# A change to a kernel

A Trainium2 kernel in Tile for eight cores. Each change is traced through the code before it is run; then its result is given, and at the end why.

## The inputs

The reference program's inputs, by name, type and shape, before any split over the cores:

~~~text
x: bfloat16 [8, 512, 32, 32]
L0_conv_norm_w: bfloat16 [512]
L0_conv_norm_b: bfloat16 [512]
L0_conv_qkv_w: bfloat16 [1536, 512]
L0_conv_qkv_b: bfloat16 [1536]
L0_conv_proj_w: bfloat16 [512, 512]
L0_conv_proj_b: bfloat16 [512]
L1_conv_gn_gamma: bfloat16 [512]
L1_conv_gn_beta: bfloat16 [512]
L1_conv_wq: bfloat16 [512, 512]
L1_conv_bq: bfloat16 [512]
L1_conv_wk: bfloat16 [512, 512]
L1_conv_bk: bfloat16 [512]
L1_conv_wv: bfloat16 [512, 512]
L1_conv_bv: bfloat16 [512]
L1_conv_wo: bfloat16 [512, 512]
L1_conv_bo: bfloat16 [512]
~~~

## The kernel

This version passes the check below.

~~~python
import math
from concourse import mybir
from concourse.libnrt import PhysicalAddress, get_dma_mask_from_physical, logical_to_physical_core_id
AF = mybir.ActivationFunctionType
ALU = mybir.AluOpType
BF = mybir.dt.bfloat16
F32 = mybir.dt.float32
AX = mybir.AxisListType
C = 512
N = 1024
CT = 4
NH = 8
HD = 64
MT = N // 128
def input_shard_spec():
    return {"x": (("core_a", "core_b", "hbm"), None, None, None)}
def _select(nc, t, ncol, base, step, mult, op, fill):
    nc.gpsimd.affine_select(
        out=t, in_=t, compare_op=op, fill=fill, base=base, pattern=[[step, ncol]], channel_multiplier=mult
    )
def kernel(tc, ins, outs):
    nc = tc.nc
    out = outs[0]
    x_d = ins["x"][0].rearrange("(t p) h w -> p t (h w)", p=128)
    outv = out.rearrange("b (t p) h w -> b p t (h w)", p=128)
    mm = nc.tensor.matmul
    V, A, G, S = nc.vector, nc.scalar, nc.gpsimd, nc.sync
    keep = tc.sbuf_pool(name="keep", bufs=1)
    psum = tc.psum_pool(name="psum", bufs=1)
    with keep as kp, psum as pp:
        def ring(dt=F32, shape=(128, 2, 512)):
            return pp.tile(list(shape), dt, name="r", tag="r", bufs=3)
        def small():
            return pp.tile([128, 16], F32, name="oS", tag=("oA", "oB")[next(tog) % 2], bufs=1)
        tog = iter(range(100000))
        x = kp.tile([128, CT, N], BF, name="x")
        y = kp.tile([128, CT, N], BF, name="y")
        kk = kp.tile([128, CT, N], BF, name="kk")
        vv = kp.tile([128, MT, C], BF, name="vv")
        yz = kp.tile([128, CT, N], BF, name="yz")
        AT = kp.tile([128, CT, C], BF, name="AT")
        WovT = kp.tile([128, CT, C], BF, name="WovT")
        wpT = kp.tile([128, CT, C], BF, name="wpT")
        vnames = [
            ("L0_conv_norm_w", 4), ("L0_conv_norm_b", 4), ("L0_conv_qkv_b", 12), ("L0_conv_proj_b", 4),
            ("L1_conv_gn_gamma", 4), ("L1_conv_gn_beta", 4), ("L1_conv_bq", 4), ("L1_conv_bv", 4), ("L1_conv_bo", 4),
        ]
        nv = sum(n for _, n in vnames)
        vraw = kp.tile([nv, 128], BF, name="vraw")
        vec = kp.tile([128, nv], BF, name="vec")
        vecf = kp.tile([128, nv], F32, name="vecf")
        ident = kp.tile([128, 128], BF, name="ident")
        grp = kp.tile([128, 128], F32, name="grp")
        ones = kp.tile([128, 128], BF, name="ones")
        onesf = kp.tile([128, 128], F32, name="onesf")
        def sm(name, shape, dt=F32):
            return kp.tile([128] + list(shape), dt, name=name)
        offs = {}
        o = 0
        for nm, n in vnames:
            offs[nm] = o
            o += n
        def col(nm, t, n=1, f=True):
            return (vecf if f else vec)[:, offs[nm] + t:offs[nm] + t + n]
        with tc.sbuf_pool(name="l0", bufs=1) as lp, tc.manual_schedule(engines={mybir.EngineType.PE}):
            h = lp.tile([128, CT, N], BF, name="h")
            q = lp.tile([128, CT, N], BF, name="q")
            k = lp.tile([128, CT, N], BF, name="k")
            va = lp.tile([128, MT, NH, HD + 1], BF, name="va")
            wT = lp.tile([128, CT, 3 * C], BF, name="wT")
            wk = lp.tile([128, CT, C], BF, name="wk")
            wq = lp.tile([128, CT, C], BF, name="wq")
            wv = lp.tile([128, CT, C], BF, name="wv")
            woT = lp.tile([128, CT, C], BF, name="woT")
            wqT = lp.tile([128, CT, C], BF, name="wqT")
            wvT = lp.tile([128, CT, C], BF, name="wvT")
            wk_d = ins["L1_conv_wk"].rearrange("(t p) c -> p t c", p=128)
            wq_d = ins["L1_conv_wq"].rearrange("(t p) c -> p t c", p=128)
            S.dma_start(out=wk[:, 0:2, :], in_=wk_d[:, 0:2, :])
            S.dma_start(out=wq[:, 0:2, :], in_=wq_d[:, 0:2, :])
            A.dma_start(out=wk[:, 2:4, :], in_=wk_d[:, 2:4, :])
            A.dma_start(out=wq[:, 2:4, :], in_=wq_d[:, 2:4, :])
            for t in range(CT):
                S.dma_start(out=x[:, t, :], in_=x_d[:, t, :])
            for nm, n in vnames:
                G.dma_start(out=vraw[offs[nm]:offs[nm] + n, :], in_=ins[nm].rearrange("(t p) -> t p", p=128))
            wqkv = ins["L0_conv_qkv_w"]
            for part in range(3):
                for t in range(CT):
                    S.dma_start_transpose(
                        out=wT[:, t, part * C:(part + 1) * C],
                        in_=wqkv[part * C:(part + 1) * C, t * 128:(t + 1) * 128],
                    )
            S.dma_start(out=wv[:], in_=ins["L1_conv_wv"].rearrange("(t p) c -> p t c", p=128))
            for nm, dst in (("L1_conv_wo", woT), ("L0_conv_proj_w", wpT), ("L1_conv_wq", wqT), ("L1_conv_wv", wvT)):
                for t in range(CT):
                    S.dma_start_transpose(out=dst[:, t, :], in_=ins[nm][:, t * 128:(t + 1) * 128])
            G.memset(ident[:], 1.0)
            _select(nc, ident[:], 128, 0, -1, 1, ALU.is_equal, 0.0)
            G.memset(grp[:], 1.0 / 16.0)
            for g in range(8):
                sl = grp[:, g * 16:(g + 1) * 16]
                _select(nc, sl, 16, -16 * g, 0, 1, ALU.is_ge, 0.0)
                _select(nc, sl, 16, 16 * g + 15, 0, -1, ALU.is_ge, 0.0)
            G.memset(ones[:], 1.0)
            G.memset(onesf[:], 1.0)
            G.memset(va[:, :, :, HD:HD + 1], 1.0)
            mhalf = kp.tile([128, 8], F32, name="mhalf")
            G.memset(mhalf[:], -0.5)
            psa = [ring(), ring()]
            for ot in range(CT):
                for ct in range(CT):
                    mm(psa[ct // 2][:, ct % 2, :], lhsT=wk[:, ot, ct * 128:(ct + 1) * 128], rhs=wq[:, ot, :], start=ot == 0, stop=ot == CT - 1)
            pt = pp.tile([128, nv], BF, name="pt", tag="oA", bufs=1)
            nc.tensor.transpose(pt[:], vraw[:], ident[0:nv, 0:nv])
            V.tensor_copy(vec[:], pt[:])
            V.tensor_copy(vecf[:], pt[:])
            for ct in range(CT):
                A.activation(AT[:, ct, :], psa[ct // 2][:, ct % 2, :], AF.Copy, scale=col("L1_conv_gn_gamma", ct))
            st3 = sm("st3", [CT, 3])
            for t in range(CT):
                bs = lp.tile([128, 2, 6], F32, name="bs", bufs=4)
                for j in range(2):
                    V.bn_stats(bs[:, j, :], x[:, t, j * 512:(j + 1) * 512])
                V.bn_aggr(st3[:, t, 0:2], bs[:].rearrange("p a b -> p (a b)"))
                V.tensor_tensor(st3[:, t, 2:3], st3[:, t, 0:1], st3[:, t, 0:1], ALU.mult)
            pg = small()
            mm(pg[:, 0:12], lhsT=grp[:], rhs=st3[:].rearrange("p a b -> p (a b)"), start=True, stop=True)
            gm = sm("gm", [CT, 3])
            V.tensor_copy(gm[:].rearrange("p a b -> p (a b)"), pg[:, 0:12])
            var = sm("var", [CT])
            V.tensor_tensor(var[:], gm[:, :, 0], gm[:, :, 0], ALU.mult)
            V.tensor_tensor(var[:], gm[:, :, 2], var[:], ALU.subtract)
            V.tensor_tensor(var[:], gm[:, :, 1], var[:], ALU.add)
            V.tensor_scalar(var[:], var[:], 0.0, 1e-5, ALU.max, ALU.add)
            rs = sm("rs", [CT])
            G.tensor_tensor(rs[:], var[:], mhalf[:, 0:CT], ALU.pow)
            sc = sm("sc", [CT])
            sh = sm("sh", [CT])
            V.tensor_tensor(sc[:], rs[:], col("L0_conv_norm_w", 0, 4), ALU.mult)
            V.tensor_tensor(sh[:], gm[:, :, 0], sc[:], ALU.mult)
            V.tensor_tensor(sh[:], col("L0_conv_norm_b", 0, 4), sh[:], ALU.subtract)
            for t in range(CT):
                V.tensor_scalar(h[:, t, :], x[:, t, :], sc[:, t:t + 1], sh[:, t:t + 1], ALU.mult, ALU.add)
            def proj_qk(items):
                ps = ring()
                for i, (is_k, t, ch) in enumerate(items):
                    base = C if is_k else 0
                    for c in range(CT):
                        mm(ps[:, i, :], lhsT=wT[:, c, base + t * 128:base + (t + 1) * 128], rhs=h[:, c, ch * 512:(ch + 1) * 512], start=c == 0, stop=c == CT - 1)
                    if is_k:
                        V.tensor_copy(k[:, t, ch * 512:(ch + 1) * 512], ps[:, i, :])
                    else:
                        V.tensor_scalar(q[:, t, ch * 512:(ch + 1) * 512], ps[:, i, :], col("L0_conv_qkv_b", t), None, ALU.add)
            def proj_v(ms):
                ps = ring()
                for i, m in enumerate(ms):
                    for c in range(CT):
                        mm(ps[:, i, :], lhsT=h[:, c, m * 128:(m + 1) * 128], rhs=wT[:, c, 2 * C:3 * C], start=c == 0, stop=c == CT - 1)
                    V.tensor_copy(va[:, m, :, 0:HD], ps[:, i, :].rearrange("p (a b) -> p a b", b=HD))
            def wov(cts):
                ps = ring()
                for i, ct in enumerate(cts):
                    for ot in range(CT):
                        mm(ps[:, i, :], lhsT=wv[:, ot, ct * 128:(ct + 1) * 128], rhs=woT[:, ot, :], start=ot == 0, stop=ot == CT - 1)
                    V.tensor_scalar(WovT[:, ct, :], ps[:, i, :], col("L1_conv_gn_gamma", ct), None, ALU.mult)
            gb = sm("gb", [CT, 2], BF)
            eq = sm("eq", [CT, 2], BF)
            ev = sm("ev", [CT, 2], BF)
            wu = sm("wu", [CT, 2], BF)
            zz = sm("zz", [CT, 2])
            pbm = sm("pbm", [CT])
            m0 = sm("m0", [1])
            msum = sm("msum", [1])
            def vec_a():
                V.tensor_reduce(msum[:], gm[:, :, 0], AX.X, ALU.add)
                ps = ring()
                mm(ps[:, 0, 0:1], lhsT=onesf[:], rhs=msum[:], start=True, stop=True)
                V.tensor_scalar(m0[:], ps[:, 0, 0:1], 1.0 / C, None, ALU.mult)
                for ct in range(CT):
                    for c in range(CT):
                        mm(ps[:, 1, ct:ct + 1], lhsT=wpT[:, c, ct * 128:(ct + 1) * 128], rhs=col("L0_conv_qkv_b", 8 + c, 1, False), start=(ct == 0 and c == 0), stop=c == CT - 1, skip_group_check=True)
                V.tensor_tensor(pbm[:], ps[:, 1, 0:4], col("L0_conv_proj_b", 0, 4), ALU.add)
                V.tensor_scalar(pbm[:], pbm[:], m0[:], None, ALU.subtract)
            def vec_b():
                V.tensor_copy(gb[:, :, 0], col("L1_conv_gn_gamma", 0, 4, False))
                V.tensor_copy(gb[:, :, 1], col("L1_conv_gn_beta", 0, 4, False))
                ps = ring()
                for i, (dst, wt_, bn) in enumerate(((eq, wqT, "L1_conv_bq"), (ev, wvT, "L1_conv_bv"))):
                    for ot in range(CT):
                        for c in range(CT):
                            mm(ps[:, i, ot * 2:ot * 2 + 2], lhsT=wt_[:, c, ot * 128:(ot + 1) * 128], rhs=gb[:, c, :], start=(c == 0 and ot == 0), stop=c == CT - 1, skip_group_check=True)
                    V.tensor_copy(dst[:, :, 0], ps[:, i, 0:8:2])
                    V.tensor_tensor(dst[:, :, 1], ps[:, i, 1:8:2], col(bn, 0, 4), ALU.add)
            def vec_c():
                ps = ring()
                for i, (wt_, e) in enumerate(((wk, eq), (woT, ev))):
                    for ct in range(CT):
                        for ot in range(CT):
                            mm(ps[:, i, ct * 2:ct * 2 + 2], lhsT=wt_[:, ot, ct * 128:(ct + 1) * 128], rhs=e[:, ot, :], start=(ct == 0 and ot == 0), stop=ot == CT - 1, skip_group_check=True)
                V.tensor_tensor(wu[:], ps[:, 0, 0:8].rearrange("p (a b) -> p a b", b=2), col("L1_conv_gn_gamma", 0, 4).unsqueeze(2).to_broadcast([128, CT, 2]), ALU.mult)
                V.tensor_copy(zz[:].rearrange("p a b -> p (a b)"), ps[:, 1, 0:8])
            on = {}
            oT = {}
            acc = {}
            def qk2(half, p, g):
                pes = []
                ss = [ring(), ring()]
                for i in range(2):
                    m = 2 * g + i
                    for hh in range(2):
                        r = slice(hh * 64, hh * 64 + 64)
                        mm(ss[i][:, hh, :], lhsT=k[r, p, m * 128:(m + 1) * 128], rhs=q[r, p, half * 512:(half + 1) * 512], start=True, stop=True)
                for i in range(2):
                    pe = lp.tile([128, 2, 512], BF, name="pe", bufs=6)
                    A.activation(pe[:], ss[i][:], AF.Exp, scale=1.0 / math.sqrt(HD))
                    pes.append(pe)
                return pes
            def pv2(half, p, g, pes):
                if g == 0:
                    acc[0] = pp.tile([128, 4, HD + 1], F32, name="oA", tag="oA", bufs=1)
                    acc[1] = pp.tile([128, 4, HD + 1], F32, name="oB", tag="oB", bufs=1)
                for i in range(2):
                    m = 2 * g + i
                    for hh in range(2):
                        for nt in range(4):
                            mm(acc[hh][:, nt, :], lhsT=pes[i][:, hh, nt * 128:(nt + 1) * 128], rhs=va[:, m, 2 * p + hh, :],
                               start=(m == 0 and nt == 0), stop=m == MT - 1, skip_group_check=True)
                if g == 3:
                    for hh in range(2):
                        rc = lp.tile([128, 4], F32, name="rc", bufs=4)
                        V.reciprocal(rc[:], acc[hh][:, :, HD])
                        V.tensor_tensor(
                            on[half][:, :, (2 * p + hh) * HD:(2 * p + hh + 1) * HD], acc[hh][:, :, 0:HD],
                            rc[:].unsqueeze(2).to_broadcast([128, 4, HD]), ALU.mult)
            def otr(half, ps_):
                pt = ring(BF, (128, 2, 1024))
                for i, p in enumerate(ps_):
                    for nt in range(4):
                        nc.tensor.transpose(pt[:, i, nt * 128:(nt + 1) * 128], on[half][:, nt, p * 128:(p + 1) * 128], ident[:])
                    V.tensor_copy(oT[half][:, p, :], pt[:, i, 0:512])
            ysum = sm("ysum", [8])
            ysq = sm("ysq", [8])
            def proj_o(half, ts):
                ps = ring()
                for j, t in enumerate(ts):
                    for c in range(CT):
                        mm(ps[:, j, :], lhsT=wpT[:, c, t * 128:(t + 1) * 128], rhs=oT[half][:, c, :], start=c == 0, stop=c == CT - 1)
                    sl = slice(half * 512, (half + 1) * 512)
                    i = half * 4 + t
                    V.scalar_tensor_tensor(y[:, t, sl], ps[:, j, :], pbm[:, t:t + 1], x[:, t, sl], ALU.add, ALU.add, accum_out=ysum[:, i:i + 1])
                    jk = lp.tile([128, 512], BF, name="jk", bufs=2)
                    A.activation(jk[:], y[:, t, sl], AF.Square, accum_out=ysq[:, i:i + 1])
            def l1_k(half, ts):
                sl = slice(half * 512, (half + 1) * 512)
                ps = ring()
                for j, t in enumerate(ts):
                    for c in range(CT):
                        mm(ps[:, j, :], lhsT=AT[:, c, t * 128:(t + 1) * 128], rhs=y[:, c, sl], start=c == 0, stop=c == CT - 1)
                    V.tensor_scalar(kk[:, t, sl], ps[:, j, :], col("L1_conv_gn_gamma", t), None, ALU.mult)
            def l1_v(jts):
                ps = ring()
                for j, jt in enumerate(jts):
                    for c in range(CT):
                        mm(ps[:, j, :], lhsT=y[:, c, jt * 128:(jt + 1) * 128], rhs=WovT[:, c, :], start=c == 0, stop=c == CT - 1)
                A.copy(vv[:, jts[0]:jts[1] + 1, :], ps[:])
            proj_qk([(True, 0, 0), (False, 0, 0)])
            proj_qk([(True, 0, 1)])
            proj_v([0, 1])
            fill = {
                (0, 0, 0): [lambda: proj_v([2, 3])],
                (0, 0, 1): [lambda: proj_v([4, 5])],
                (0, 0, 2): [lambda: proj_v([6, 7]), lambda: proj_qk([(True, 1, 0), (False, 1, 0)])],
                (0, 0, 3): [lambda: proj_qk([(True, 1, 1)])],
                (0, 1, 0): [lambda: proj_qk([(True, 2, 0)])],
                (0, 1, 1): [lambda: proj_qk([(False, 2, 0), (True, 2, 1)])],
                (0, 1, 2): [lambda: proj_qk([(True, 3, 0)])],
                (0, 1, 3): [lambda: proj_qk([(False, 3, 0), (True, 3, 1)])],
                (0, 2, 0): [lambda: proj_qk([(False, 0, 1)])],
                (0, 2, 1): [lambda: proj_qk([(False, 1, 1)])],
                (0, 2, 2): [lambda: proj_qk([(False, 2, 1)])],
                (0, 2, 3): [lambda: proj_qk([(False, 3, 1)])],
                (0, 3, 0): [vec_a, lambda: wov([0])],
                (0, 3, 1): [vec_b, lambda: wov([1])],
                (0, 3, 2): [vec_c, lambda: wov([2])],
                (0, 3, 3): [lambda: wov([3])],
                (1, 0, 1): [lambda: otr(0, [0, 1]), lambda: otr(0, [2, 3])],
                (1, 0, 2): [lambda: proj_o(0, [0])],
                (1, 0, 3): [lambda: proj_o(0, [1])],
                (1, 1, 0): [lambda: proj_o(0, [2])],
                (1, 1, 1): [lambda: proj_o(0, [3])],
                (1, 1, 3): [lambda: l1_k(0, [0])],
                (1, 2, 0): [lambda: l1_k(0, [1])],
                (1, 2, 1): [lambda: l1_k(0, [2])],
                (1, 2, 2): [lambda: l1_k(0, [3])],
                (1, 3, 1): [lambda: otr(1, [0, 1])],
            }
            seq = [(hf, p, g) for hf in range(2) for p in range(4) for g in range(4)]
            prev = None
            for hf in range(2):
                on[hf] = lp.tile([128, 4, C], BF, name="on", bufs=2)
                oT[hf] = lp.tile([128, CT, 512], BF, name="oT", bufs=2)
            for st in seq:
                pes = qk2(*st)
                if prev is not None:
                    pv2(*prev[0], prev[1])
                for f in fill.get(st, []):
                    f()
                prev = (st, pes)
            pv2(*prev[0], prev[1])
            l1_v([0, 1])
            otr(1, [2, 3])
            l1_v([2, 3])
            proj_o(1, [0, 1])
            proj_o(1, [2, 3])
            l1_k(1, [0, 1])
            l1_k(1, [2, 3])
            s2 = sm("s2", [2])
            V.tensor_reduce(s2[:, 0:1], ysum[:], AX.X, ALU.add)
            V.tensor_reduce(s2[:, 1:2], ysq[:], AX.X, ALU.add)
            ps = small()
            mm(ps[:, 0:2], lhsT=onesf[:], rhs=s2[:], start=True, stop=True)
            tot = sm("tot", [2])
            V.tensor_scalar(tot[:], ps[:, 0:2], 1.0 / (C * N), None, ALU.mult)
            l1_v([4, 5])
            l1_v([6, 7])
            v1 = sm("v1", [1])
            V.tensor_tensor(v1[:], tot[:, 0:1], tot[:, 0:1], ALU.mult)
            V.tensor_tensor(v1[:], tot[:, 1:2], v1[:], ALU.subtract)
            V.tensor_scalar(v1[:], v1[:], 0.0, 1e-5, ALU.max, ALU.add)
            rstd = sm("rstd", [1])
            G.tensor_tensor(rstd[:], v1[:], mhalf[:, 0:1], ALU.pow)
            rsc = sm("rsc", [1])
            V.tensor_scalar(rsc[:], rstd[:], 1.0 / math.sqrt(C), None, ALU.mult)
            esc = sm("esc", [1])
            V.tensor_tensor(esc[:], rstd[:], rsc[:], ALU.mult)
            nmr = sm("nmr", [1])
            V.tensor_scalar(nmr[:], tot[:, 0:1], rstd[:], -1.0, ALU.mult, ALU.mult)
            ps = small()
            for jt in range(MT):
                for c in range(CT):
                    mm(ps[:, jt * 2:jt * 2 + 2], lhsT=y[:, c, jt * 128:(jt + 1) * 128], rhs=wu[:, c, :], start=(jt == 0 and c == 0), stop=c == CT - 1, skip_group_check=True)
            kd = sm("kd", [16])
            V.tensor_copy(kd[:], ps[:])
            kb = sm("kb", [MT])
            V.scalar_tensor_tensor(kb[:], kd[:, 0:16:2], nmr[:], kd[:, 1:16:2], ALU.mult, ALU.add)
            V.tensor_scalar(kb[:], kb[:], rsc[:], None, ALU.mult)
            zc = sm("zc", [CT])
            V.scalar_tensor_tensor(zc[:], zz[:, :, 0], nmr[:], zz[:, :, 1], ALU.mult, ALU.add)
            V.scalar_tensor_tensor(zc[:], zc[:], m0[:], col("L1_conv_bo", 0, 4), ALU.add, ALU.add)
            for t in range(CT):
                V.tensor_scalar(yz[:, t, :], y[:, t, :], zc[:, t:t + 1], None, ALU.add)
        WS = [384, 384, 256]
        GR = [2, 2, 1]
        P, SP = mybir.EngineType.Pool, mybir.EngineType.SP
        with tc.sbuf_pool(name="l1", bufs=1, reuse_waits="tile") as lp, tc.manual_schedule(engines={mybir.EngineType.PE}):
            pieces = []
            i0 = 0
            for ch, W in enumerate(WS):
                for t0 in range(0, CT, GR[ch]):
                    pieces.append((ch, i0, W, t0, GR[ch]))
                i0 += W
            res = [lp.tile([128, g, W], BF, name=f"res{i}") for i, (ch, i0, W, t0, g) in enumerate(pieces)]
            every = [lp.tile([128, 8, g * W], BF, name=f"every{i}") for i, (ch, i0, W, t0, g) in enumerate(pieces)]
            rank0 = [list(range(8))]
            p1 = {}
            pa = {}
            R = {}
            def qk(ch):
                W = WS[ch]
                isl = slice(sum(WS[:ch]), sum(WS[:ch]) + W)
                p1[ch] = lp.tile([128, MT, W], BF, name="p1", bufs=2)
                pa[ch] = lp.tile([128, W], F32, name="pa", bufs=2)
                for g in range(4):
                    s = ring()
                    for i in range(2):
                        jt = 2 * g + i
                        for c in range(CT):
                            mm(s[:, i, 0:W], lhsT=kk[:, c, jt * 128:(jt + 1) * 128], rhs=y[:, c, isl], start=c == 0, stop=c == CT - 1)
                    for i in range(2):
                        jt = 2 * g + i
                        A.activation(p1[ch][:, jt, :], s[:, i, 0:W], AF.Exp, scale=esc[:], bias=kb[:, jt:jt + 1])
                        if jt == 1:
                            V.tensor_tensor(pa[ch][:], p1[ch][:, 0, :], p1[ch][:, 1, :], ALU.add)
                        elif jt > 1:
                            V.tensor_tensor(pa[ch][:], pa[ch][:], p1[ch][:, jt, :], ALU.add)
            def denom(ch):
                W = WS[ch]
                accb = lp.tile([128, W], BF, name="accb", bufs=2)
                V.tensor_copy(accb[:], pa[ch][:])
                R[ch] = lp.tile([128, W], F32, name="R", bufs=2)
                ps = pp.tile([128, 16], F32, name="oS", tag="oA", bufs=1)
                for it in range(W // 128):
                    mm(ps[:, it:it + 1], lhsT=accb[:, it * 128:(it + 1) * 128], rhs=ones[:, 0:1], start=it == 0, stop=True, skip_group_check=True)
                rc = lp.tile([128, 4], F32, name="rc1", bufs=2)
                V.reciprocal(rc[:, 0:W // 128], ps[:, 0:W // 128])
                V.tensor_scalar(rc[:, 0:W // 128], rc[:, 0:W // 128], rstd[:], None, ALU.mult)
                dg = lp.tile([128, 4, 128], BF, name="dg", bufs=2)
                for it in range(W // 128):
                    V.tensor_scalar(dg[:, it, :], ident[:], rc[:, it:it + 1], None, ALU.mult)
                return dg
            def bcast(ch, dg):
                W = WS[ch]
                psr = pp.tile([128, 512], F32, name="oR", tag="oB", bufs=1)
                mm(psr[:, 0:W], lhsT=ones[:], rhs=dg[:].rearrange("p a b -> p (a b)")[:, 0:W], start=True, stop=True)
                A.copy(R[ch][:], psr[:, 0:W])
            def pv(ch, ts):
                W = WS[ch]
                i0 = sum(WS[:ch])
                ps = ring()
                for i, t in enumerate(ts):
                    for jt in range(MT):
                        mm(ps[:, i, 0:W], lhsT=vv[:, jt, t * 128:(t + 1) * 128], rhs=p1[ch][:, jt, :], start=jt == 0, stop=jt == MT - 1)
                return ps
            def fin(ch, ps, ts):
                W = WS[ch]
                i0 = sum(WS[:ch])
                for i, t in enumerate(ts):
                    tm = lp.tile([128, W], BF, name="tm", bufs=4)
                    V.tensor_tensor(tm[:], ps[:, i, 0:W], R[ch][:], ALU.mult)
                    j = next(n for n, pc in enumerate(pieces) if pc[0] == ch and pc[3] <= t < pc[3] + pc[4])
                    V.tensor_tensor(res[j][:, t - pieces[j][3], :], tm[:], yz[:, t, i0:i0 + W], ALU.add)
            with tc.collective(replica_groups=rank0, shared_outs=[e[:] for e in every], sems=len(pieces)) as cc:
                def send(j):
                    ch, i0, W, t0, g = pieces[j]
                    for arm in tc.SwitchCoreId([P, SP], n=128):
                        rank = arm.logical % 8
                        if rank:
                            dst = PhysicalAddress.from_phys(logical_to_physical_core_id(arm.logical - rank, arm.node_id_4, trn_type="TRN2"))
                            mask = get_dma_mask_from_physical(arm.pa.phys, dst.phys)
                            engs = [e for e in range(16) if mask >> e & 1][-8:]
                            cc.remote_dma(every[j][:, rank, :], res[j][:].rearrange("p a b -> p (a b)"), remote_sem=cc.sems[j], pid=dst.pnc, routing_id=dst.rid, dma_engine_mask=sum(1 << e for e in engs))
                        else:
                            if j == 0:
                                cc.wait_entry_barrier(synchronizes=[e[:] for e in every])
                            cc.wait_inc(cc.sems[j], 56, acquire=[every[j][:]])
                            for b in range(8):
                                src = res[j][:] if b == 0 else every[j][:, b].rearrange("p (t w) -> p t w", t=g)
                                S.dma_start(out=outv[b][:, t0:t0 + g, i0:i0 + W], in_=src)
                qk(0)
                for ch in range(len(WS)):
                    if ch + 1 < len(WS):
                        qk(ch + 1)
                    dg = denom(ch)
                    ps = pv(ch, [0, 1])
                    bcast(ch, dg)
                    fin(ch, ps, [0, 1])
                    ps = pv(ch, [2, 3])
                    fin(ch, ps, [2, 3])
                    for j, pc in enumerate(pieces):
                        if pc[0] == ch:
                            send(j)
~~~

## The check

Each version is built for the chip and then run in the instruction-level simulator with its race detector on. The run must end, and the outputs must be finite and agree with the reference within bounds. A version can fail by a data race, a semaphore race, a deadlock, NaN or inf, wrong values, a read of memory that it has not written, or a refusal by the build. The simulator fills memory that was never written with NaN and refuses most reads of bytes that still belong to an earlier tile. Tile gives a tile its slot at its first write; tiles of one tag take their slots in the order in which the code first writes them, while other ready work may be reordered; a deadlock over slots is found when the kernel is built.

## Change 1, to the kernel above

~~~diff
--- before.py
+++ after.py
@@ -76,16 +76,16 @@
             wvT = lp.tile([128, CT, C], BF, name="wvT")
             wk_d = ins["L1_conv_wk"].rearrange("(t p) c -> p t c", p=128)
             wq_d = ins["L1_conv_wq"].rearrange("(t p) c -> p t c", p=128)
-            S.dma_start(out=wk[:, 0:2, :], in_=wk_d[:, 0:2, :])
-            S.dma_start(out=wq[:, 0:2, :], in_=wq_d[:, 0:2, :])
-            A.dma_start(out=wk[:, 2:4, :], in_=wk_d[:, 2:4, :])
-            A.dma_start(out=wq[:, 2:4, :], in_=wq_d[:, 2:4, :])
             for t in range(CT):
-                S.dma_start(out=x[:, t, :], in_=x_d[:, t, :])
+                (S, A)[t % 2].dma_start(out=x[:, t, :], in_=x_d[:, t, :])
             for nm, n in vnames:
                 G.dma_start(out=vraw[offs[nm]:offs[nm] + n, :], in_=ins[nm].rearrange("(t p) -> t p", p=128))
+            S.dma_start(out=wk[:, 0:2, :], in_=wk_d[:, 0:2, :])
+            A.dma_start(out=wq[:, 0:2, :], in_=wq_d[:, 0:2, :])
+            S.dma_start(out=wk[:, 2:4, :], in_=wk_d[:, 2:4, :])
+            A.dma_start(out=wq[:, 2:4, :], in_=wq_d[:, 2:4, :])
             wqkv = ins["L0_conv_qkv_w"]
-            for part in range(3):
+            for part in (1, 0, 2):
                 for t in range(CT):
                     S.dma_start_transpose(
                         out=wT[:, t, part * C:(part + 1) * C],
@@ -117,20 +117,25 @@
             V.tensor_copy(vecf[:], pt[:])
             for ct in range(CT):
                 A.activation(AT[:, ct, :], psa[ct // 2][:, ct % 2, :], AF.Copy, scale=col("L1_conv_gn_gamma", ct))
-            st3 = sm("st3", [CT, 3])
-            for t in range(CT):
+            st2 = sm("st2", [CT, 2])
+            for t in (0, 2, 3):
                 bs = lp.tile([128, 2, 6], F32, name="bs", bufs=4)
                 for j in range(2):
                     V.bn_stats(bs[:, j, :], x[:, t, j * 512:(j + 1) * 512])
-                V.bn_aggr(st3[:, t, 0:2], bs[:].rearrange("p a b -> p (a b)"))
-                V.tensor_tensor(st3[:, t, 2:3], st3[:, t, 0:1], st3[:, t, 0:1], ALU.mult)
+                ag = lp.tile([128, 2], F32, name="ag", bufs=4)
+                V.bn_aggr(ag[:], bs[:].rearrange("p a b -> p (a b)"))
+                V.tensor_copy(st2[:, t, 0:1], ag[:, 0:1])
+                V.scalar_tensor_tensor(st2[:, t, 1:2], ag[:, 0:1], ag[:, 0:1], ag[:, 1:2], ALU.mult, ALU.add)
+            jx = lp.tile([128, N], BF, name="jx", bufs=2)
+            A.activation(jx[:], x[:, 1, :], AF.Copy, scale=1.0 / N, accum_out=st2[:, 1, 0:1])
+            jx = lp.tile([128, N], BF, name="jx", bufs=2)
+            A.activation(jx[:], x[:, 1, :], AF.Square, scale=1.0 / math.sqrt(N), accum_out=st2[:, 1, 1:2])
             pg = small()
-            mm(pg[:, 0:12], lhsT=grp[:], rhs=st3[:].rearrange("p a b -> p (a b)"), start=True, stop=True)
-            gm = sm("gm", [CT, 3])
-            V.tensor_copy(gm[:].rearrange("p a b -> p (a b)"), pg[:, 0:12])
+            mm(pg[:, 0:8], lhsT=grp[:], rhs=st2[:].rearrange("p a b -> p (a b)"), start=True, stop=True)
+            gm = sm("gm", [CT, 2])
+            V.tensor_copy(gm[:].rearrange("p a b -> p (a b)"), pg[:, 0:8])
             var = sm("var", [CT])
-            V.tensor_tensor(var[:], gm[:, :, 0], gm[:, :, 0], ALU.mult)
-            V.tensor_tensor(var[:], gm[:, :, 2], var[:], ALU.subtract)
+            V.scalar_tensor_tensor(var[:], gm[:, :, 0], -1.0, gm[:, :, 0], ALU.mult, ALU.mult)
             V.tensor_tensor(var[:], gm[:, :, 1], var[:], ALU.add)
             V.tensor_scalar(var[:], var[:], 0.0, 1e-5, ALU.max, ALU.add)
             rs = sm("rs", [CT])
@@ -142,28 +147,32 @@
             V.tensor_tensor(sh[:], col("L0_conv_norm_b", 0, 4), sh[:], ALU.subtract)
             for t in range(CT):
                 V.tensor_scalar(h[:, t, :], x[:, t, :], sc[:, t:t + 1], sh[:, t:t + 1], ALU.mult, ALU.add)
-            def proj_qk(items):
+            def u_qk(is_k, t, ch):
+                def f(ps):
+                    base = C if is_k else 0
+                    for c in range(CT):
+                        mm(ps, lhsT=wT[:, c, base + t * 128:base + (t + 1) * 128], rhs=h[:, c, ch * 512:(ch + 1) * 512], start=c == 0, stop=c == CT - 1)
+                    if is_k:
+                        V.tensor_copy(k[:, t, ch * 512:(ch + 1) * 512], ps)
+                    else:
+                        V.tensor_scalar(q[:, t, ch * 512:(ch + 1) * 512], ps, col("L0_conv_qkv_b", t), None, ALU.add)
+                return f
+            def u_v(m):
+                def f(ps):
+                    for c in range(CT):
+                        mm(ps, lhsT=h[:, c, m * 128:(m + 1) * 128], rhs=wT[:, c, 2 * C:3 * C], start=c == 0, stop=c == CT - 1)
+                    V.tensor_copy(va[:, m, :, 0:HD], ps.rearrange("p (a b) -> p a b", b=HD))
+                return f
+            def u_wov(ct):
+                def f(ps):
+                    for ot in range(CT):
+                        mm(ps, lhsT=wv[:, ot, ct * 128:(ct + 1) * 128], rhs=woT[:, ot, :], start=ot == 0, stop=ot == CT - 1)
+                    V.tensor_scalar(WovT[:, ct, :], ps, col("L1_conv_gn_gamma", ct), None, ALU.mult)
+                return f
+            def run(*units):
                 ps = ring()
-                for i, (is_k, t, ch) in enumerate(items):
-                    base = C if is_k else 0
-                    for c in range(CT):
-                        mm(ps[:, i, :], lhsT=wT[:, c, base + t * 128:base + (t + 1) * 128], rhs=h[:, c, ch * 512:(ch + 1) * 512], start=c == 0, stop=c == CT - 1)
-                    if is_k:
-                        V.tensor_copy(k[:, t, ch * 512:(ch + 1) * 512], ps[:, i, :])
-                    else:
-                        V.tensor_scalar(q[:, t, ch * 512:(ch + 1) * 512], ps[:, i, :], col("L0_conv_qkv_b", t), None, ALU.add)
-            def proj_v(ms):
-                ps = ring()
-                for i, m in enumerate(ms):
-                    for c in range(CT):
-                        mm(ps[:, i, :], lhsT=h[:, c, m * 128:(m + 1) * 128], rhs=wT[:, c, 2 * C:3 * C], start=c == 0, stop=c == CT - 1)
-                    V.tensor_copy(va[:, m, :, 0:HD], ps[:, i, :].rearrange("p (a b) -> p a b", b=HD))
-            def wov(cts):
-                ps = ring()
-                for i, ct in enumerate(cts):
-                    for ot in range(CT):
-                        mm(ps[:, i, :], lhsT=wv[:, ot, ct * 128:(ct + 1) * 128], rhs=woT[:, ot, :], start=ot == 0, stop=ot == CT - 1)
-                    V.tensor_scalar(WovT[:, ct, :], ps[:, i, :], col("L1_conv_gn_gamma", ct), None, ALU.mult)
+                for i, u in enumerate(units):
+                    u(ps[:, i, :])
             gb = sm("gb", [CT, 2], BF)
             eq = sm("eq", [CT, 2], BF)
             ev = sm("ev", [CT, 2], BF)
@@ -241,59 +250,67 @@
                     V.tensor_copy(oT[half][:, p, :], pt[:, i, 0:512])
             ysum = sm("ysum", [8])
             ysq = sm("ysq", [8])
-            def proj_o(half, ts):
-                ps = ring()
-                for j, t in enumerate(ts):
-                    for c in range(CT):
-                        mm(ps[:, j, :], lhsT=wpT[:, c, t * 128:(t + 1) * 128], rhs=oT[half][:, c, :], start=c == 0, stop=c == CT - 1)
+            def u_po(half, t):
+                def f(ps):
+                    for c in range(CT):
+                        mm(ps, lhsT=wpT[:, c, t * 128:(t + 1) * 128], rhs=oT[half][:, c, :], start=c == 0, stop=c == CT - 1)
                     sl = slice(half * 512, (half + 1) * 512)
                     i = half * 4 + t
-                    V.scalar_tensor_tensor(y[:, t, sl], ps[:, j, :], pbm[:, t:t + 1], x[:, t, sl], ALU.add, ALU.add, accum_out=ysum[:, i:i + 1])
+                    V.scalar_tensor_tensor(y[:, t, sl], ps, pbm[:, t:t + 1], x[:, t, sl], ALU.add, ALU.add, accum_out=ysum[:, i:i + 1])
                     jk = lp.tile([128, 512], BF, name="jk", bufs=2)
                     A.activation(jk[:], y[:, t, sl], AF.Square, accum_out=ysq[:, i:i + 1])
-            def l1_k(half, ts):
-                sl = slice(half * 512, (half + 1) * 512)
-                ps = ring()
-                for j, t in enumerate(ts):
-                    for c in range(CT):
-                        mm(ps[:, j, :], lhsT=AT[:, c, t * 128:(t + 1) * 128], rhs=y[:, c, sl], start=c == 0, stop=c == CT - 1)
-                    V.tensor_scalar(kk[:, t, sl], ps[:, j, :], col("L1_conv_gn_gamma", t), None, ALU.mult)
-            def l1_v(jts):
-                ps = ring()
-                for j, jt in enumerate(jts):
-                    for c in range(CT):
-                        mm(ps[:, j, :], lhsT=y[:, c, jt * 128:(jt + 1) * 128], rhs=WovT[:, c, :], start=c == 0, stop=c == CT - 1)
-                A.copy(vv[:, jts[0]:jts[1] + 1, :], ps[:])
-            proj_qk([(True, 0, 0), (False, 0, 0)])
-            proj_qk([(True, 0, 1)])
-            proj_v([0, 1])
+                return f
+            def u_lk(half, t, act=False):
+                def f(ps):
+                    sl = slice(half * 512, (half + 1) * 512)
+                    for c in range(CT):
+                        mm(ps, lhsT=AT[:, c, t * 128:(t + 1) * 128], rhs=y[:, c, sl], start=c == 0, stop=c == CT - 1)
+                    if act:
+                        A.activation(kk[:, t, sl], ps, AF.Copy, scale=col("L1_conv_gn_gamma", t))
+                    else:
+                        V.tensor_scalar(kk[:, t, sl], ps, col("L1_conv_gn_gamma", t), None, ALU.mult)
+                return f
+            def u_lv(jt):
+                def f(ps):
+                    for c in range(CT):
+                        mm(ps, lhsT=y[:, c, jt * 128:(jt + 1) * 128], rhs=WovT[:, c, :], start=c == 0, stop=c == CT - 1)
+                    A.copy(vv[:, jt, :], ps)
+                return f
+            def U(*units):
+                return lambda: run(*units)
+            run(u_qk(True, 0, 0), u_qk(False, 0, 0))
             fill = {
-                (0, 0, 0): [lambda: proj_v([2, 3])],
-                (0, 0, 1): [lambda: proj_v([4, 5])],
-                (0, 0, 2): [lambda: proj_v([6, 7]), lambda: proj_qk([(True, 1, 0), (False, 1, 0)])],
-                (0, 0, 3): [lambda: proj_qk([(True, 1, 1)])],
-                (0, 1, 0): [lambda: proj_qk([(True, 2, 0)])],
-                (0, 1, 1): [lambda: proj_qk([(False, 2, 0), (True, 2, 1)])],
-                (0, 1, 2): [lambda: proj_qk([(True, 3, 0)])],
-                (0, 1, 3): [lambda: proj_qk([(False, 3, 0), (True, 3, 1)])],
-                (0, 2, 0): [lambda: proj_qk([(False, 0, 1)])],
-                (0, 2, 1): [lambda: proj_qk([(False, 1, 1)])],
-                (0, 2, 2): [lambda: proj_qk([(False, 2, 1)])],
-                (0, 2, 3): [lambda: proj_qk([(False, 3, 1)])],
-                (0, 3, 0): [vec_a, lambda: wov([0])],
-                (0, 3, 1): [vec_b, lambda: wov([1])],
-                (0, 3, 2): [vec_c, lambda: wov([2])],
-                (0, 3, 3): [lambda: wov([3])],
-                (1, 0, 1): [lambda: otr(0, [0, 1]), lambda: otr(0, [2, 3])],
-                (1, 0, 2): [lambda: proj_o(0, [0])],
-                (1, 0, 3): [lambda: proj_o(0, [1])],
-                (1, 1, 0): [lambda: proj_o(0, [2])],
-                (1, 1, 1): [lambda: proj_o(0, [3])],
-                (1, 1, 3): [lambda: l1_k(0, [0])],
-                (1, 2, 0): [lambda: l1_k(0, [1])],
-                (1, 2, 1): [lambda: l1_k(0, [2])],
-                (1, 2, 2): [lambda: l1_k(0, [3])],
+                (0, 0, 0): [U(u_v(0), u_v(1))],
+                (0, 0, 1): [U(u_qk(True, 0, 1), u_v(2))],
+                (0, 0, 2): [U(u_v(3), u_v(4))],
+                (0, 0, 3): [U(u_v(5), u_v(6)), U(u_qk(True, 1, 0), u_qk(False, 1, 0))],
+                (0, 1, 0): [U(u_v(7), u_qk(True, 1, 1))],
+                (0, 1, 1): [U(u_qk(True, 2, 0))],
+                (0, 1, 2): [U(u_qk(False, 2, 0))],
+                (0, 1, 3): [U(u_qk(True, 2, 1))],
+                (0, 2, 0): [U(u_qk(True, 3, 0))],
+                (0, 2, 1): [U(u_qk(False, 3, 0))],
+                (0, 2, 2): [U(u_qk(True, 3, 1))],
+                (0, 2, 3): [U(u_qk(False, 0, 1))],
+                (0, 3, 0): [U(u_wov(0))],
+                (0, 3, 1): [vec_a],
+                (0, 3, 2): [U(u_wov(1))],
+                (0, 3, 3): [U(u_qk(False, 1, 1))],
+                (1, 0, 0): [U(u_wov(2))],
+                (1, 0, 1): [lambda: otr(0, [0, 1])],
+                (1, 0, 2): [lambda: otr(0, [2, 3])],
+                (1, 0, 3): [U(u_po(0, 0))],
+                (1, 1, 0): [U(u_qk(False, 2, 1))],
+                (1, 1, 1): [U(u_po(0, 1))],
+                (1, 1, 2): [U(u_po(0, 2))],
+                (1, 1, 3): [U(u_qk(False, 3, 1))],
+                (1, 2, 0): [U(u_po(0, 3))],
+                (1, 2, 1): [U(u_wov(3))],
+                (1, 2, 2): [vec_b],
+                (1, 2, 3): [U(u_lk(0, 0))],
+                (1, 3, 0): [vec_c],
                 (1, 3, 1): [lambda: otr(1, [0, 1])],
+                (1, 3, 2): [U(u_lk(0, 1))],
             }
             seq = [(hf, p, g) for hf in range(2) for p in range(4) for g in range(4)]
             prev = None
@@ -307,14 +324,15 @@
                 for f in fill.get(st, []):
                     f()
                 prev = (st, pes)
+            run(u_lk(0, 2), u_lk(0, 3))
             pv2(*prev[0], prev[1])
-            l1_v([0, 1])
+            run(u_lv(0), u_lv(1))
             otr(1, [2, 3])
-            l1_v([2, 3])
-            proj_o(1, [0, 1])
-            proj_o(1, [2, 3])
-            l1_k(1, [0, 1])
-            l1_k(1, [2, 3])
+            run(u_lv(2), u_lv(3))
+            run(u_po(1, 0), u_po(1, 1))
+            run(u_po(1, 2), u_po(1, 3))
+            run(u_lk(1, 0), u_lk(1, 1, True))
+            run(u_lk(1, 2), u_lk(1, 3, True))
             s2 = sm("s2", [2])
             V.tensor_reduce(s2[:, 0:1], ysum[:], AX.X, ALU.add)
             V.tensor_reduce(s2[:, 1:2], ysq[:], AX.X, ALU.add)
@@ -322,8 +340,8 @@
             mm(ps[:, 0:2], lhsT=onesf[:], rhs=s2[:], start=True, stop=True)
             tot = sm("tot", [2])
             V.tensor_scalar(tot[:], ps[:, 0:2], 1.0 / (C * N), None, ALU.mult)
-            l1_v([4, 5])
-            l1_v([6, 7])
+            run(u_lv(4), u_lv(5))
+            run(u_lv(6), u_lv(7))
             v1 = sm("v1", [1])
             V.tensor_tensor(v1[:], tot[:, 0:1], tot[:, 0:1], ALU.mult)
             V.tensor_tensor(v1[:], tot[:, 1:2], v1[:], ALU.subtract)
@@ -350,8 +368,8 @@
             V.scalar_tensor_tensor(zc[:], zc[:], m0[:], col("L1_conv_bo", 0, 4), ALU.add, ALU.add)
             for t in range(CT):
                 V.tensor_scalar(yz[:, t, :], y[:, t, :], zc[:, t:t + 1], None, ALU.add)
-        WS = [384, 384, 256]
-        GR = [2, 2, 1]
+        WS = [256, 256, 256, 256]
+        GR = [2, 2, 2, 2]
         P, SP = mybir.EngineType.Pool, mybir.EngineType.SP
         with tc.sbuf_pool(name="l1", bufs=1, reuse_waits="tile") as lp, tc.manual_schedule(engines={mybir.EngineType.PE}):
             pieces = []
@@ -437,16 +455,21 @@
                             for b in range(8):
                                 src = res[j][:] if b == 0 else every[j][:, b].rearrange("p (t w) -> p t w", t=g)
                                 S.dma_start(out=outv[b][:, t0:t0 + g, i0:i0 + W], in_=src)
+                def emit(ch):
+                    dg = denom(ch)
+                    for ts in ([0, 1], [2, 3]):
+                        ps = pv(ch, ts)
+                        if ts[0] == 0:
+                            bcast(ch, dg)
+                        fin(ch, ps, ts)
+                        for j, pc in enumerate(pieces):
+                            if pc[0] == ch and pc[3] in ts:
+                                send(j)
                 qk(0)
-                for ch in range(len(WS)):
-                    if ch + 1 < len(WS):
-                        qk(ch + 1)
-                    dg = denom(ch)
-                    ps = pv(ch, [0, 1])
-                    bcast(ch, dg)
-                    fin(ch, ps, [0, 1])
-                    ps = pv(ch, [2, 3])
-                    fin(ch, ps, [2, 3])
-                    for j, pc in enumerate(pieces):
-                        if pc[0] == ch:
-                            send(j)
+                qk(1)
+                emit(0)
+                qk(2)
+                emit(1)
+                qk(3)
+                emit(2)
+                emit(3)
~~~

### Trace

1. Hunks in order.
   - Loads: x alternates the S and A queues; wk and wq follow it; the wT transposes run part 1, 0, 2, all still on S.
   - Statistics: st3 [4,3] becomes st2 [4,2]. Tile t=1 goes to ScalarE through jx (bufs=2) and accum_out; ag (bufs=4) is new; pg uses 8 columns; gm is [4,2].
   - Units: proj_qk, proj_v, wov, proj_o, l1_k and l1_v become u_* closures. `run` takes one ring tile (tag "r", 3 slots of two banks) and gives unit i the bank `ps[:, i, :]`.
   - Fill table: rewritten; the up-front proj_qk of k(0,1) and `proj_v([0, 1])` move into it.
   - Tail: u_lk(0,2) and u_lk(0,3) come before the last pv2; two u_lk use ACT.
   - Layer 1: WS four times 256, GR all 2; `emit` sends each piece after its own fin.

2. Loads. Each x, wk and wq slice still has one writer into the same tile, and all transposes stay on one issuing engine. Tile tracks the reads of wT against its writes, so part order only alters timing. Closed by the unchanged destinations `wT[:, t, part * C:(part + 1) * C]`.

3. Statistics: is st2 filled before pg? V writes t = 0, 2, 3 in both columns through `V.tensor_copy(st2[:, t, 0:1], ...)` and the scalar_tensor_tensor. ScalarE writes t=1 through the two accum_out operands.
   - Values: for t=1, Copy with scale 1/N summed over 1024 gives the mean; Square with scale 1/sqrt(N) gives E[x²]. For the others, ag mean times mean plus variance is E[x²].
   - var is then -mean² + E[x²], clamped, plus 1e-5. That is the same quantity as before.
   - The pg matmul has 8 columns of rhs and 8 of output, and the copy to gm has 8. `vec_a` reads `gm[:, :, 0]`, still the mean. The pointer scalar `ag[:, 0:1]` is [P,1] in SBUF, which the Trainium skill's Vector engine page allows. Nothing wrong here.

4. Units and PSUM. For `run(u_qk(True,0,0), u_qk(False,0,0))`, unit 0 fills bank 0 of the tile and V evacuates it; unit 1 fills bank 1. One bank is 512 fp32, and each ps is [128,512]. Each group starts with c == 0 and ends with c == 3, alone in its bank. A single-unit run uses bank 0 only, and only bank 0 is read. `ps.rearrange("p (a b) -> p a b", b=HD)` gives 8 by 64, matching va. The banks hold.

5. The loop order for the fill table, from the unchanged code: `pes = qk2(*st)`, then `pv2(*prev[0], prev[1])`, then `for f in fill.get(st, [])`. PE is under `tc.manual_schedule(engines={mybir.EngineType.PE})`, so its instructions keep this written order. A fill at step n therefore follows the pv2 of step n-1's state.

6. k and q against qk2. qk2 with g reads k columns m = 2g, 2g+1, so chunk 0 for g = 0, 1 and chunk 1 for g = 2, 3.
   - p=0: k(0,0) and q(0,0) are written before the loop; k(0,1) is in fill (0,0,1), before qk2(0,0,2).
   - p=1: k(1,0), q(1,0) at (0,0,3), before (0,1,0); k(1,1) at (0,1,0), before (0,1,2).
   - p=2: k(2,0) at (0,1,1), q(2,0) at (0,1,2), k(2,1) at (0,1,3), before (0,2,0).
   - p=3: (0,2,0), (0,2,1), (0,2,2), before (0,3,0).
   - Half 1: q(0,1) at (0,2,3); q(1,1) at (0,3,3); q(2,1) at (1,1,0), before (1,2,0); q(3,1) at (1,1,3), before (1,3,0).
   Every q and k read has an earlier writer.

7. va against pv2. Does each `rhs=va[:, m, 2 * p + hh, :]` have a writer before it?
   - Step (0,0,0): no pv2; the fill writes va m = 0, 1.
   - Step (0,0,1): pv2(0,0,0) reads m = 0, 1, both written. The fill then writes k(0,1) and va m = 2 only.
   - Step (0,0,2): pv2(0,0,1) reads m = 2 and m = 3. The only writer of m = 3 is u_v(3), in `(0, 0, 2): [U(u_v(3), u_v(4))]`, which is issued after this pv2.
   - Step (0,0,3): pv2(0,0,2) reads m = 4, 5; u_v(5) sits in the fill of this same step, after it.
   - Step (0,1,0): pv2(0,0,3) reads m = 6, 7; u_v(7) comes in this step's fill, again after.
   So three reads, of m = 3, 5 and 7, precede their writes. Formerly m = 0, 1 were done before the loop and `(0, 0, 0)` held m = 2, 3, one step of lead.

8. Could something else have filled va[:, 3, :, 0:64]? The only other writer is `G.memset(va[:, :, :, HD:HD + 1], 1.0)`, which covers element 64 of each 65 and gives the tile its slot. Elements 0 to 63 at m = 3 have never been written at that point. Could Tile reverse the order? The read comes first in the traced program, so the later V copy is a write-after-read dependence that waits for the matmul, and PE is in manual order. The pool l0 is the first opened after keep, so no earlier tile's data lies there; the bytes are the simulator's NaN fill. The matmul for m = 3, hh = 0, nt = 0 consumes them and accumulates into oA, and from there `on` and the outputs would be NaN. This certainly fails.

9. The rest of the table, briefly. vec_a at (0,3,1) writes pbm before u_po(0,0) at (1,0,3). otr(0, [0,1]) at (1,0,1) follows the pv2(0,3,3) of step (1,0,0). u_po(0,3) at (1,2,0) precedes u_lk(0,0) at (1,2,3). vec_b at (1,2,2) precedes vec_c at (1,3,0). WovT ct = 0 to 3 is complete by (1,2,1), before u_lv. No second ordering fault.

10. Layer 1: 4 chunks by 2 groups gives 8 pieces. Formerly 2 + 2 + 4 = 8, so the semaphore count stays 8. `every` was 4 × 12 KiB + 4 × 4 KiB = 64 KiB per partition and is now 8 × 8 KiB = 64 KiB. p1, pa, R and dg have bufs=2, and qk(2) is emitted after emit(0), qk(3) after emit(1), so slot reuse follows the last readers in program order. send(j) follows the fin that writes both rows of res[j].

11. Weighing. The read of va[:, 3, :, 0:64] by pv2(0,0,1) occurs on every schedule, early in the run, and before any cross-core work. The forecast is a failure by a read of never-written memory. NaN in the accumulators is its consequence and might be the form in which it is reported.

Verdict before the run: it reads memory that it has not written, or goes out of bounds (chance of passing: 3 in 100).

### Result

The version read memory that it had not written, or went out of bounds.

~~~text
concourse.bass_interp.WorkerFailure: Worker process crashed during simulation: 1 (exit code 1), 2 (exit code 1), 3 (exit code 1), 4 (exit code 1), 5 (exit code 1), 6 (exit code 1), 7 (exit code 1), 8 (exit code 1)
Worker 1 raised RuntimeError: Attempt to read data for sbuf tensor va_123 (id: 24) accessed memory that's partially uninitialized
(The other workers' errors are in this exception's `raised`, and on stderr.)
~~~

## Trying a fix

Step 7 found this fault. The message's `va_123` is the tile `va`, partially uninitialized because row 3 lacks its elements 0 to 63 when `pv2(0, 0, 1)` reads it. Rows 5 and 7 carry the same slip and are mended too.

~~~diff
--- before.py
+++ after.py
@@ -282,8 +282,8 @@
             fill = {
                 (0, 0, 0): [U(u_v(0), u_v(1))],
-                (0, 0, 1): [U(u_qk(True, 0, 1), u_v(2))],
-                (0, 0, 2): [U(u_v(3), u_v(4))],
-                (0, 0, 3): [U(u_v(5), u_v(6)), U(u_qk(True, 1, 0), u_qk(False, 1, 0))],
-                (0, 1, 0): [U(u_v(7), u_qk(True, 1, 1))],
+                (0, 0, 1): [U(u_qk(True, 0, 1), u_v(2)), U(u_v(3))],
+                (0, 0, 2): [U(u_v(4), u_v(5))],
+                (0, 0, 3): [U(u_v(6), u_v(7)), U(u_qk(True, 1, 0), u_qk(False, 1, 0))],
+                (0, 1, 0): [U(u_qk(True, 1, 1))],
                 (0, 1, 1): [U(u_qk(True, 2, 0))],
                 (0, 1, 2): [U(u_qk(False, 2, 0))],
~~~

Rows 2 and 3 are now written in step (0,0,1), rows 4 and 5 in (0,0,2), rows 6 and 7 in (0,0,3), each one step before its `pv2`. The k and q units keep their steps. One more ring tile is taken in (0,0,1); it is evacuated by V without waiting on later PE work, so three slots suffice. A fault hidden so far in the layer 1 pieces or the eight-core sends remains possible but looks unlikely. Chance of passing: 90 in 100.

The patched version passed the check.

The pass confirms that the reordered fills suffice and that no second fault stops the run; the patched version was not run on a chip. The patch cures the fault; beyond the order that the reads of `va` need, it can add the slot wait of the one extra ring tile. It gives up the pairing of `u_v(7)` with `u_qk(True, 1, 1)` and the single fill of (0,0,1), which now takes two ring tiles. A separate `U(u_v(3))` in (0,0,0) would also supply m = 3 in time.

## Why change 1 failed

Each loop step traces `pv2(*prev[0], prev[1])` ahead of its own fills, so a block of V has to be written before the loop or in an earlier step than the one that issues the pv2 reading it. The rule comes from the code's program order. Before the change, `proj_v([0, 1])` ahead of the loop kept V a pair further on. A chip would be harmed too: by the code the matmul takes whatever bytes lie in those V rows, so the attention sums would be wrong.

The trace in hindsight. The forecast was right. Step 7 decided it, and step 8 rightly ruled out another writer and a reversed order. The orderings listed in step 9 hold in the printed table, and the pass of the patched version agrees with them.

The result settles the form left open in step 11: the checker stops at the read, before any NaN is reported.

To carry over. When a change moves producers into a fill table of a software-pipelined loop, list for each step which blocks the consumer issued before that step's fills reads, and check that each was written before the loop or in an earlier step.
